# A change to a kernel

A Trainium2 kernel in Tile. Each change is traced through the code before it is run; then its result is given, and at the end why.

## The kernel

This version passes the check below.

~~~python
from contextlib import ExitStack
import concourse.bass as bass
import concourse.tile as tile
from concourse import mybir
from concourse._compat import with_exitstack
from concourse.masks import make_identity, make_upper_triangular
F32 = mybir.dt.float32
I32 = mybir.dt.int32
AF = mybir.ActivationFunctionType
ALU = mybir.AluOpType
AX = mybir.AxisListType
P = 128
N, C, L = 16, 64, 512
NT = N * C // P
DC = L // P
KVH, GRP, HD = 8, 4, 128
E, FI = 16, 256
TOPK = 4
LH = L // 2
LE = 8
GE = 4
EPS = 1e-5
RB = NT
NB = 47
SURE = 32
WB = 4
ROUND = float(3 << 22)
@with_exitstack
def decoder_layer(
    ctx: ExitStack,
    tc: tile.TileContext,
    x: bass.AP,
    ctxt: bass.AP,
    mask: bass.AP,
    wq: bass.AP,
    wk: bass.AP,
    wv: bass.AP,
    wo: bass.AP,
    qw: bass.AP,
    kw: bass.AP,
    gate: bass.AP,
    bias: bass.AP,
    wg: bass.AP,
    wu: bass.AP,
    wd: bass.AP,
    sg: bass.AP,
    su: bass.AP,
    sd: bass.AP,
    halves: bass.AP,
    blocks: bass.AP,
    before: bass.AP,
    out: bass.AP,
):
    nc = tc.nc
    V, S, T, G = nc.vector, nc.scalar, nc.tensor, nc.gpsimd
    const = ctx.enter_context(tc.tile_pool(name="const", bufs=1))
    keep = ctx.enter_context(tc.tile_pool(name="keep", bufs=1))
    small = ctx.enter_context(tc.tile_pool(name="small", bufs=4))
    heads = ExitStack()
    kvp = heads.enter_context(tc.tile_pool(name="kvp", bufs=1))
    wqp = heads.enter_context(tc.tile_pool(name="wqp", bufs=2))
    psum = ctx.enter_context(tc.tile_pool(name="psum", bufs=3, space=bass.MemoryType.PSUM))
    def bank(tag, bufs):
        return psum.tile([P, 512], F32, tag=tag, name=tag, bufs=bufs)
    def mm_bank():
        return bank("mm", 3)
    def tr_bank():
        return bank("tr", 2)
    def sc_bank():
        return bank("sc", 3)
    xnT = keep.tile([P, DC, NT * P], F32, tag="xnT", name="xnT")
    acc = keep.tile([P, NT, L], F32, tag="acc", name="acc")
    kT = kvp.tile([P, KVH, NT * P], F32, tag="kT", name="kT")
    v = kvp.tile([P, NT, KVH * HD], F32, tag="v", name="v")
    dram = ctx.enter_context(tc.tile_pool(name="dram", bufs=1, space=bass.MemoryType.DRAM))
    rows_d = dram.tile([NT * P + P, L], F32, tag="rows", name="rows_d")
    sums_d = dram.tile([NT * P + P, L], F32, tag="sums", name="sums_d")
    p1 = ExitStack()
    one = p1.enter_context(tc.tile_pool(name="one", bufs=1))
    two = p1.enter_context(tc.tile_pool(name="two", bufs=2))
    xs = one.tile([P, N, LH], F32, tag="xs", name="xs")
    xf = one.tile([P, N * LH], F32, tag="xn", name="xf")
    xn = xf.rearrange("p (n l) -> p n l", n=N)
    xg = xf.rearrange("p (g n e) -> p g n e", n=N, e=LE)
    wk_sb = one.tile([P, DC, KVH * HD], F32, tag="wk", name="wk_sb")
    wv_sb = one.tile([P, DC, KVH * HD], F32, tag="wv", name="wv_sb")
    ctx_tiles = {}
    def load_ctx(i):
        ct = two.tile([P, DC, P], F32, tag="ctx", name="ct")
        nc.sync.dma_start(ct, ctxt[i])
        ctx_tiles[i] = ct
    load_ctx(0)
    for h in range(2):
        cols = slice(h * 512, (h + 1) * 512)
        nc.sync.dma_start(wk_sb[:, :, cols], wk[:, :, cols])
    for q in range(4):
        for h in range(2):
            S.dma_start(
                xs[h * C : (h + 1) * C, 4 * q : 4 * q + 4, :],
                x[4 * q : 4 * q + 4, :, h * LH : (h + 1) * LH].rearrange("n c l -> c n l"),
            )
    load_ctx(1)
    for h in range(2):
        cols = slice(h * 512, (h + 1) * 512)
        nc.sync.dma_start(wv_sb[:, :, cols], wv[:, :, cols])
    ident = const.tile([P, P], F32, tag="ident", name="ident")
    make_identity(nc, ident)
    halves_sb = const.tile([P, P], F32, tag="halves", name="halves_sb")
    G.dma_start(halves_sb, halves)
    blocks_sb = const.tile([P, P], F32, tag="blocks", name="blocks_sb")
    G.dma_start(blocks_sb, blocks)
    before_sb = const.tile([P, E, E], F32, tag="before", name="before_sb")
    G.dma_start(before_sb, before.partition_broadcast(P))
    mask_sb = const.tile([P, C], F32, tag="mask", name="mask_sb")
    for h in range(2):
        G.dma_start(mask_sb[h * C : (h + 1) * C, :], mask)
    qw_sb = const.tile([P, 1], F32, tag="qw", name="qw_sb")
    G.dma_start(qw_sb, qw)
    kw_sb = const.tile([P, 1], F32, tag="kw", name="kw_sb")
    G.dma_start(kw_sb, kw)
    gate_sb = const.tile([P, DC, E], F32, tag="gate", name="gate_sb")
    G.dma_start(gate_sb, gate)
    bias_sb = const.tile([P, E], F32, tag="bias", name="bias_sb")
    G.dma_start(bias_sb, bias.partition_broadcast(P))
    eps_sb = const.tile([P, 1], F32, tag="eps", name="eps_sb")
    V.memset(eps_sb, EPS)
    wq_tiles = {}
    def load_wq(g):
        w = wqp.tile([P, DC, GRP * HD], F32, tag="wq", name="wq_sb")
        nc.sync.dma_start(w, wq[g])
        wq_tiles[g] = w
    def split_norm(dst_of, src):
        st = small.tile([P, N, 6], F32, tag="st", name="st", bufs=1)
        mv = small.tile([P, N, 2], F32, tag="mv", name="mv", bufs=1)
        for n in range(N):
            V.bn_stats(st[:, n, :], src[:, n, :])
            V.bn_aggr(mv[:, n, :], st[:, n, :])
        mh = small.tile([P, N], F32, tag="mh", name="mh", bufs=1)
        V.tensor_copy(mh, mv[:, :, 0])
        pm = tr_bank()
        T.matmul(pm[:, :N], halves_sb, mh, start=True, stop=True)
        mean = small.tile([P, N], F32, tag="mean", name="mean", bufs=1)
        V.tensor_copy(mean, pm[:, :N])
        dev = small.tile([P, N], F32, tag="dev", name="dev", bufs=1)
        V.tensor_sub(dev, mh, mean)
        V.tensor_mul(dev, dev, dev)
        V.tensor_add(dev, dev, mv[:, :, 1])
        pv = tr_bank()
        T.matmul(pv[:, :N], halves_sb, dev, start=True, stop=True)
        std = small.tile([P, N], F32, tag="std", name="std", bufs=1)
        S.activation(std, pv[:, :N], AF.Sqrt, bias=eps_sb)
        rstd = small.tile([P, N], F32, tag="rstd", name="rstd", bufs=1)
        V.reciprocal(rstd, std)
        for n in range(N):
            dst = dst_of(n)
            row = src[:, n, :]
            if len(dst.shape) == 3:
                row = row.rearrange("p (g e) -> p g e", e=LE)
            V.tensor_scalar(
                dst, row, mean[:, n : n + 1], rstd[:, n : n + 1], ALU.subtract, ALU.mult
            )
    def keys_values(i):
        ct = ctx_tiles.pop(i)
        if i + 2 < NT:
            load_ctx(i + 2)
        kraw = two.tile([P, KVH, HD], F32, tag="kraw", name="kraw")
        ss = small.tile([P, KVH], F32, tag="ss", name="ss")
        for h in range(2):
            kp = mm_bank()
            for d in range(DC):
                T.matmul(
                    kp, ct[:, d, :], wk_sb[:, d, h * 512 : (h + 1) * 512],
                    start=(d == 0), stop=(d == DC - 1),
                )
            kh = kraw[:, 4 * h : 4 * h + 4, :]
            S.activation(kh.rearrange("p h d -> p (h d)"), kp, AF.Square)
            V.tensor_reduce(ss[:, 4 * h : 4 * h + 4], kh, AX.X, ALU.add)
            V.tensor_copy(kh.rearrange("p h d -> p (h d)"), kp)
        for h in range(2):
            vp = mm_bank()
            for d in range(DC):
                T.matmul(
                    vp, ct[:, d, :], wv_sb[:, d, h * 512 : (h + 1) * 512],
                    start=(d == 0), stop=(d == DC - 1),
                )
            S.copy(v[:, i, h * 512 : (h + 1) * 512], vp)
        rk = small.tile([P, KVH], F32, tag="rk", name="rk")
        S.activation(rk, ss, AF.Sqrt, bias=eps_sb, scale=1.0 / HD)
        V.reciprocal(rk, rk)
        V.tensor_mul(kraw, kraw, rk.unsqueeze(2).to_broadcast([P, KVH, HD]))
        for h in range(2):
            tp = tr_bank()
            for j in range(4):
                T.transpose(tp[:, j * P : (j + 1) * P], kraw[:, 4 * h + j, :], ident)
            S.activation(
                kT[:, 4 * h : 4 * h + 4, i * P : (i + 1) * P],
                tp.rearrange("p (j t) -> p j t", j=4), AF.Copy, scale=kw_sb,
            )
    def batch_attention(q):
        g0 = q * GE * LE
        def group(g, rows=slice(0, P)):
            return xf[rows, (q * GE + g) * P : (q * GE + g + 1) * P]
        qp = tr_bank()
        for g in range(GE):
            T.transpose(qp[:, g * P : (g + 1) * P], group(g), ident)
        qt = two.tile([P, GE, P], F32, tag="qt1", name="qt1")
        S.copy(qt.rearrange("p g c -> p (g c)"), qp)
        probs = []
        for h in range(2):
            hs = slice(h * C, (h + 1) * C)
            sp = sc_bank()
            for g in range(GE):
                T.matmul(
                    sp[:, g * P : (g + 1) * P], group(g, hs), group(g, hs),
                    start=True, stop=True,
                )
            pr = two.tile([P, GE, P], F32, tag="pr", name="pr", bufs=3)
            V.scalar_tensor_tensor(
                pr, sp.rearrange("p (g m) -> p g m", g=GE), C**-0.5,
                blocks_sb.unsqueeze(1).to_broadcast([P, GE, P]), ALU.mult, ALU.add,
            )
            nm = small.tile([P, GE], F32, tag="nm", name="nm")
            V.tensor_reduce(nm, pr, AX.X, ALU.max, negate=True)
            rs = small.tile([P, GE], F32, tag="rs", name="rs")
            for g in range(GE):
                S.activation(
                    pr[:, g, :], pr[:, g, :], AF.Exp, bias=nm[:, g : g + 1],
                    accum_out=rs[:, g : g + 1],
                )
            V.reciprocal(rs, rs)
            V.tensor_mul(pr, pr, rs.unsqueeze(2).to_broadcast([P, GE, P]))
            probs.append(pr)
        mp = sc_bank()
        for h in range(2):
            tp = tr_bank()
            for g in range(GE):
                T.transpose(tp[:, g * P : (g + 1) * P], probs[h][:, g, :], ident)
            pt = two.tile([P, GE, P], F32, tag="pt1", name="pt1")
            S.copy(pt.rearrange("p g n -> p (g n)"), tp)
            for g in range(GE):
                T.matmul(
                    mp[h * C : (h + 1) * C, g * P : (g + 1) * P],
                    qt[:, g, h * C : (h + 1) * C], pt[:, g, :], start=True, stop=True,
                )
        xv = xs[:, :, g0 : g0 + GE * LE].rearrange("p n (g e) -> p g n e", e=LE)
        V.tensor_add(xv, mp.rearrange("p (g n e) -> p g n e", g=GE, e=LE), xv)
    keys_values(0)
    split_norm(lambda n: xg[:, :, n, :], xs)
    for n in range(N):
        xv = xs[:, n, :].rearrange("p (g e) -> p g e", e=LE)
        G.tensor_add(xv, xv, xg[:, :, n, :])
    keys_values(1)
    for i in range(4):
        batch_attention(2 * i)
        keys_values(i + 2)
        batch_attention(2 * i + 1)
    for h2 in range(2):
        for h in range(2):
            G.dma_start(
                acc[h2 * C : (h2 + 1) * C, :, h * LH : (h + 1) * LH],
                xs[h * C : (h + 1) * C, :, :].rearrange("c (i b) l -> c i b l", b=2)[:, :, h2, :],
            )
    split_norm(lambda n: xn[:, n, :], xs)
    load_wq(0)
    load_wq(1)
    keys_values(6)
    keys_values(7)
    for n0 in range(0, N, 4):
        for k in range(2):
            tp = tr_bank()
            for j in range(4):
                T.transpose(tp[:, j * P : (j + 1) * P], xn[:, n0 + j, k * P : (k + 1) * P], ident)
            for h in range(2):
                src = tp.rearrange("p (j h c) -> p j h c", j=4, h=2)[:, :, h, :]
                dst = xnT[:, 2 * h + k, n0 * C : (n0 + 4) * C].rearrange("p (j c) -> p j c", j=4)
                if h == 0:
                    V.tensor_copy(dst, src)
                else:
                    S.copy(dst, src)
    p1.close()
    work = heads.enter_context(tc.tile_pool(name="work", bufs=2))
    shared = ctx.enter_context(tc.tile_pool(name="shared", bufs=1, side="right"))
    route = ctx.enter_context(tc.tile_pool(name="route", bufs=1, side="right"))
    wo_tiles = {}
    def load_wo(g):
        w = work.tile([P, GRP, L], F32, tag="wo", name="wo_sb")
        nc.sync.dma_start(w, wo[g])
        wo_tiles[g] = w
    q_raw, q_ss, q_rs = {}, {}, {}
    def queries(g, u):
        if u == 0:
            q_ss[g] = small.tile([P, NT, GRP], F32, tag="qss", name="qss", bufs=2)
        w = wq_tiles[g]
        for i in (2 * u, 2 * u + 1):
            qp = mm_bank()
            for d in range(DC):
                T.matmul(
                    qp, xnT[:, d, i * P : (i + 1) * P], w[:, d, :],
                    start=(d == 0), stop=(d == DC - 1),
                )
            raw = work.tile([P, GRP, HD], F32, tag="qraw", name="qraw", bufs=10)
            S.activation(raw.rearrange("p h d -> p (h d)"), qp, AF.Square)
            V.tensor_reduce(q_ss[g][:, i, :], raw, AX.X, ALU.add)
            V.tensor_copy(raw.rearrange("p h d -> p (h d)"), qp)
            q_raw[g, i] = raw
        if u == NT // 2 - 1:
            rs = small.tile([P, NT, GRP], F32, tag="qrs", name="qrs", bufs=2)
            S.activation(rs, q_ss.pop(g), AF.Sqrt, bias=eps_sb, scale=1.0 / HD)
            V.reciprocal(rs, rs)
            q_rs[g] = rs
    def normed_queries(g, i):
        raw = q_raw.pop((g, i))
        V.tensor_mul(raw, raw, q_rs[g][:, i, :].unsqueeze(2).to_broadcast([P, GRP, HD]))
        tp = tr_bank()
        for j in range(GRP):
            T.transpose(tp[:, j * P : (j + 1) * P], raw[:, j, :], ident)
        qt = work.tile([P, 2, GRP, C], F32, tag="qt", name="qt", bufs=3)
        S.activation(
            qt.rearrange("p b h q -> p h b q"),
            tp.rearrange("p (h b q) -> p h b q", h=GRP, b=2), AF.Copy, scale=qw_sb,
        )
        return qt
    def softmaxed(g, u):
        sp = sc_bank()
        for j in range(2):
            i = 2 * u + j
            qt = normed_queries(g, i)
            for hp in range(2):
                for b in range(2):
                    k0 = i * P + b * C
                    at = ((j * 2 + hp) * 2 + b) * C
                    T.matmul(
                        sp[:, at : at + C], qt[:, b, 2 * hp : 2 * hp + 2, :],
                        kT[:, g, k0 : k0 + C], start=True, stop=True,
                    )
        pr = work.tile([P, 8, C], F32, tag="prob", name="prob")
        V.scalar_tensor_tensor(
            pr, sp.rearrange("p (a k) -> p a k", a=8), HD**-0.5,
            mask_sb.unsqueeze(1).to_broadcast([P, 8, C]), ALU.mult, ALU.add,
        )
        mx = small.tile([P, 8], F32, tag="mx", name="mx")
        V.tensor_reduce(mx, pr, AX.X, ALU.max)
        V.tensor_sub(pr, pr, mx.unsqueeze(2).to_broadcast([P, 8, C]))
        S.activation(pr, pr, AF.Exp)
        sm = small.tile([P, 8], F32, tag="sm", name="sm")
        V.tensor_reduce(sm, pr, AX.X, ALU.add)
        V.reciprocal(sm, sm)
        V.tensor_mul(pr, pr, sm.unsqueeze(2).to_broadcast([P, 8, C]))
        return pr
    def attended(g, u, pr):
        tp = tr_bank()
        for a in range(4):
            T.transpose(
                tp[:, a * P : (a + 1) * P], pr[:, 2 * a : 2 * a + 2, :], ident
            )
        pt = work.tile([P, 2, 2 * P], F32, tag="pt", name="pt")
        S.copy(pt.rearrange("p j t -> p (j t)"), tp)
        at = work.tile([P, 2 * GRP, P], F32, tag="at", name="at")
        pv = [sc_bank() for _ in range(2)]
        for j in range(2):
            for b in range(2):
                rows = slice(b * C, (b + 1) * C)
                T.matmul(
                    pv[b][:, j * 256 : (j + 1) * 256],
                    v[rows, 2 * u + j, g * HD : (g + 1) * HD], pt[rows, j, :],
                    start=True, stop=True,
                )
        V.tensor_copy(at[:, :, :C], pv[0].rearrange("p (a q) -> p a q", a=2 * GRP))
        S.copy(at[:, :, C:], pv[1].rearrange("p (a q) -> p a q", a=2 * GRP))
        return at
    def projected(g, u, at):
        w = wo_tiles[g]
        for j in range(2):
            i = 2 * u + j
            op = mm_bank()
            for h in range(GRP):
                T.matmul(
                    op, at[:, j * GRP + h, :], w[:, h, :], start=(h == 0), stop=(h == GRP - 1)
                )
            V.tensor_add(acc[:, i, :], op, acc[:, i, :])
    def normed_tile(i):
        st = small.tile([P, 6], F32, tag="st3", name="st3")
        mv = small.tile([P, 2], F32, tag="mv3", name="mv3")
        V.bn_stats(st, acc[:, i, :])
        V.bn_aggr(mv, st)
        rs = small.tile([P, 1], F32, tag="rs3", name="rs3")
        S.activation(rs, mv[:, 1:2], AF.Sqrt, bias=eps_sb)
        V.reciprocal(rs, rs)
        xm = route.tile([P, L], F32, tag="xm", name="xm", bufs=2)
        V.tensor_scalar(xm, acc[:, i, :], mv[:, 0:1], rs, ALU.subtract, ALU.mult)
        tp = tr_bank()
        for d in range(DC):
            T.transpose(tp[:, d * P : (d + 1) * P], xm[:, d * P : (d + 1) * P], ident)
        S.copy(xnT[:, :, i * P : (i + 1) * P], tp.rearrange("p (d t) -> p d t", d=DC))
        nc.sync.dma_start(rows_d[i * P : (i + 1) * P, :], xm)
    zero_sb = route.tile([P, L], F32, tag="xm", name="zero_sb", bufs=2)
    G.memset(zero_sb, 0.0)
    G.dma_start(sums_d[NT * P :, :], zero_sb)
    G.dma_start(rows_d[NT * P :, :], zero_sb)
    ones_sb = route.tile([P, P], F32, tag="ones", name="ones_sb")
    G.memset(ones_sb, 1.0)
    tri_sb = route.tile([P, P], F32, tag="tri", name="tri_sb")
    make_upper_triangular(nc, tri_sb, diag=False)
    iota_sb = route.tile([P, P], F32, tag="iota", name="iota_sb")
    G.iota(iota_sb, [[1, P]], channel_multiplier=0, allow_small_or_imprecise_dtypes=True)
    region_sb = route.tile([P, E], F32, tag="region", name="region_sb")
    G.iota(region_sb, [[NT * P, E]], channel_multiplier=0, allow_small_or_imprecise_dtypes=True)
    choice_sb = route.tile([P, TOPK, E], F32, tag="choice", name="choice_sb")
    G.iota(choice_sb, [[1, TOPK], [0, E]], channel_multiplier=0, allow_small_or_imprecise_dtypes=True)
    token_sb = route.tile([P, NT], F32, tag="token", name="token_sb")
    G.iota(token_sb, [[P, NT]], base=-NT * P, channel_multiplier=1, allow_small_or_imprecise_dtypes=True)
    part_i = route.tile([P, 1], I32, tag="parti", name="part_i")
    G.iota(part_i, [[0, 1]], channel_multiplier=1)
    owner_i = route.tile([P, 1], I32, tag="owneri", name="owner_i")
    V.tensor_single_scalar(owner_i, part_i, 3, ALU.logical_shift_right)
    first_i = route.tile([P, 1], I32, tag="firsti", name="first_i")
    V.tensor_single_scalar(first_i, part_i, RB - 1, ALU.bitwise_and)
    owner_sb = route.tile([P, 1], F32, tag="owner", name="owner_sb")
    V.tensor_copy(owner_sb, owner_i)
    first_sb = route.tile([P, 1], F32, tag="first", name="first_sb")
    V.tensor_copy(first_sb, first_i)
    V.tensor_scalar_mul(first_sb, first_sb, float(P))
    pad_sb = route.tile([P, 1], F32, tag="pad", name="pad_sb")
    V.tensor_copy(pad_sb, part_i)
    V.tensor_scalar_add(pad_sb, pad_sb, float(NT * P))
    taken = route.tile([P, NT + 1, E], F32, tag="taken", name="taken")
    V.memset(taken[:, 0, :], 0.0)
    def routed(i):
        lp = tr_bank()
        for d in range(DC):
            T.matmul(
                lp[:, :E], xnT[:, d, i * P : (i + 1) * P], gate_sb[:, d, :],
                start=(d == 0), stop=(d == DC - 1),
            )
        sc = route.tile([P, E], F32, tag="rsc", name="rsc", bufs=2)
        S.activation(sc, lp[:, :E], AF.Sigmoid)
        V.tensor_add(sc, sc, bias_sb)
        other = sc.unsqueeze(1).to_broadcast([P, E, E])
        own = sc.unsqueeze(2).to_broadcast([P, E, E])
        gt = route.tile([P, E, E], F32, tag="gt", name="gt", bufs=1)
        eq = route.tile([P, E, E], F32, tag="eq", name="eq", bufs=1)
        rank = route.tile([P, E], F32, tag="rank", name="rank", bufs=2)
        V.tensor_tensor(gt, other, own, ALU.is_gt)
        V.tensor_tensor(eq, other, own, ALU.is_equal)
        V.tensor_mul(eq, eq, before_sb)
        V.tensor_add(gt, gt, eq)
        V.tensor_reduce(rank, gt, AX.X, ALU.add)
        sel = route.tile([P, E], F32, tag="sel", name="sel", bufs=2)
        V.tensor_single_scalar(sel, rank, TOPK - 0.5, ALU.is_lt)
        cw = route.tile([P, E], F32, tag="cw", name="cw", bufs=2)
        den = route.tile([P, 1], F32, tag="den", name="den", bufs=2)
        V.tensor_mul(cw, sel, sc)
        V.tensor_reduce(den, cw, AX.X, ALU.add)
        V.tensor_scalar_add(den, den, 1e-20)
        V.reciprocal(den, den)
        V.tensor_scalar_mul(cw, cw, den)
        V.tensor_add(taken[:, i + 1, :], taken[:, i, :], sel)
        pp = tr_bank()
        T.matmul(pp[:, :E], ones_sb, taken[:, i, :], start=True, stop=False)
        T.matmul(pp[:, :E], tri_sb, sel, start=False, stop=True)
        slot = route.tile([P, E], F32, tag="slot", name="slot", bufs=2)
        V.tensor_add(slot, pp[:, :E], region_sb)
        oh = route.tile([P, TOPK, E], F32, tag="oh", name="oh", bufs=2)
        V.tensor_tensor(oh, rank.unsqueeze(1).to_broadcast([P, TOPK, E]), choice_sb, ALU.is_equal)
        pick = route.tile([P, 2, TOPK, E], F32, tag="pick", name="pick", bufs=2)
        V.tensor_mul(pick[:, 0], oh, slot.unsqueeze(1).to_broadcast([P, TOPK, E]))
        V.tensor_mul(pick[:, 1], oh, cw.unsqueeze(1).to_broadcast([P, TOPK, E]))
        got = route.tile([P, 2, TOPK], F32, tag="got", name="got", bufs=2)
        V.tensor_reduce(got, pick, AX.X, ALU.add)
        col = route.tile([P, TOPK], F32, tag="col", name="col", bufs=2)
        V.tensor_scalar(col, got[:, 0], 1.0 / P, (P - 1) / (2.0 * P), ALU.mult, ALU.subtract)
        V.tensor_scalar(col, col, ROUND, ROUND, ALU.add, ALU.subtract)
        row = route.tile([P, TOPK], F32, tag="row", name="row", bufs=2)
        V.scalar_tensor_tensor(row, col, -float(P), got[:, 0], ALU.mult, ALU.add)
        val = route.tile([P, TOPK], F32, tag="val", name="val", bufs=2)
        V.tensor_scalar(val, row, -1.0, token_sb[:, i : i + 1], ALU.mult, ALU.add)
        for k in range(TOPK):
            at_col = route.tile([P, P], F32, tag="atcol", name="at_col", bufs=4)
            V.tensor_scalar(at_col, iota_sb, col[:, k : k + 1], None, ALU.is_equal)
            at_row = route.tile([P, 2, P], F32, tag="atrow", name="at_row", bufs=4)
            V.tensor_scalar(
                at_row[:, 0], iota_sb, row[:, k : k + 1], val[:, k : k + 1], ALU.is_equal, ALU.mult
            )
            V.tensor_scalar(
                at_row[:, 1], iota_sb, row[:, k : k + 1], got[:, 1, k : k + 1], ALU.is_equal, ALU.mult
            )
            first, last = i == 0 and k == 0, i == NT - 1 and k == TOPK - 1
            T.matmul(
                table[:, : 2 * P], at_col, at_row.rearrange("p s t -> p (s t)"), start=first, stop=last
            )
    shared_w = {}
    def load_shared():
        sw1 = wqp.tile([P, 2, DC, FI], F32, tag="wq", name="sw1")
        sw2 = wqp.tile([P, FI // P, L], F32, tag="wq", name="sw2")
        nc.sync.dma_start(sw1[:, 0], sg)
        nc.sync.dma_start(sw1[:, 1], su)
        nc.sync.dma_start(sw2, sd)
        shared_w[1], shared_w[2] = sw1, sw2
    def shared_hidden(th):
        z = shared.tile([P, FI // P, 512], F32, tag="sz", name="sz", bufs=2)
        sw1 = shared_w[1]
        for ic in range(FI // P):
            ps = [sc_bank() for _ in range(2)]
            for s in range(2):
                for d in range(DC):
                    T.matmul(
                        ps[s], sw1[:, s, d, ic * P : (ic + 1) * P],
                        xnT[:, d, th * 512 : (th + 1) * 512],
                        start=(d == 0), stop=(d == DC - 1),
                    )
            si = shared.tile([P, 512], F32, tag="ssi", name="ssi", bufs=2)
            S.activation(si, ps[0], AF.Silu)
            V.tensor_mul(z[:, ic, :], ps[1], si)
        return z
    def shared_out(th, z, j):
        sw2 = shared_w[2]
        op = mm_bank()
        for ic in range(FI // P):
            T.matmul(
                op, z[:, ic, j * P : (j + 1) * P], sw2[:, ic, :],
                start=(ic == 0), stop=(ic == FI // P - 1),
            )
        i = th * 4 + j
        V.tensor_add(acc[:, i, :], op, acc[:, i, :])
        nc.sync.dma_start(sums_d[i * P : (i + 1) * P, :], acc[:, i, :])
    load_wo(0)
    for u in range(NT // 2):
        queries(0, u)
    late = None
    for g in range(KVH):
        if g + 2 < KVH:
            load_wq(g + 2)
        if g + 1 < KVH:
            load_wo(g + 1)
        else:
            load_shared()
            table = mm_bank()
        for u in range(NT // 2):
            pr = softmaxed(g, u)
            if late is not None:
                projected(*late)
                if late[0] == KVH - 1:
                    for i in (2 * late[1], 2 * late[1] + 1):
                        normed_tile(i)
                        routed(i)
            if g + 1 < KVH:
                queries(g + 1, u)
            late = (g, u, attended(g, u, pr))
    projected(*late)
    for i in (NT - 2, NT - 1):
        normed_tile(i)
    for i in (NT - 2, NT - 1):
        routed(i)
    totals = route.tile([P, E, RB], F32, tag="totals", name="totals")
    V.tensor_copy(totals, taken[:, NT, :].unsqueeze(2).to_broadcast([P, E, RB]))
    np_ = tr_bank()
    T.matmul(np_[:, 0:1], totals.rearrange("p e r -> p (e r)"), ones_sb[:, 0:1], start=True, stop=True)
    used = route.tile([P, 1], F32, tag="used", name="used")
    V.tensor_tensor(used, np_[:, 0:1], first_sb, ALU.is_gt)
    jp = tr_bank()
    T.matmul(jp[:, 0:1], tri_sb, used, start=True, stop=True)
    place = route.tile([P, 1], F32, tag="place", name="place")
    V.tensor_copy(place, jp[:, 0:1])
    chosen = route.tile([P, NB + 1], F32, tag="chosen", name="chosen")
    V.tensor_scalar(chosen, iota_sb[:, : NB + 1], place, used, ALU.is_equal, ALU.mult)
    table_sb = route.tile([P, 2 * P], F32, tag="table", name="table_sb")
    V.tensor_copy(table_sb, table[:, : 2 * P])
    bp = tr_bank()
    T.matmul(bp[:1, 128 : 128 + NB + 1], owner_sb, chosen, start=True, stop=True)
    T.matmul(bp[:1, 192 : 192 + NB + 1], ones_sb[:, 0:1], chosen, start=True, stop=True)
    T.matmul(bp[:, : NB + 1], table_sb[:, :P], chosen, start=True, stop=True)
    T.matmul(bp[:, 64 : 64 + NB + 1], table_sb[:, P:], chosen, start=True, stop=True)
    expert = route.tile([1, NB + 1], F32, tag="expert", name="expert")
    V.tensor_copy(expert, bp[:1, 128 : 128 + NB + 1])
    fresh = route.tile([1, NB + 1], F32, tag="fresh", name="fresh")
    V.memset(fresh, 1.0)
    runs, turns = (t[:, :SURE].rearrange("o (w r) -> o w r", w=WB) for t in (expert, fresh))
    V.tensor_tensor(turns[:, :, 1:], runs[:, :, 1:], runs[:, :, : SURE // WB - 1], ALU.not_equal)
    V.tensor_tensor(
        fresh[:, SURE + WB :], expert[:, SURE + WB :], expert[:, SURE : NB + 1 - WB], ALU.not_equal
    )
    V.tensor_mul(fresh, fresh, bp[:1, 192 : 192 + NB + 1])
    in_use = route.tile([1, 1], F32, tag="inuse", name="in_use")
    V.tensor_reduce(in_use, bp[:1, 192 : 192 + NB + 1], AX.X, ALU.add)
    steer = route.tile([1, 2, NB + 1], I32, tag="steer", name="steer")
    count = route.tile([1, 1], I32, tag="count", name="count")
    V.tensor_copy(count, in_use)
    V.tensor_copy(steer[:, 0, :], expert)
    V.tensor_copy(steer[:, 1, :], fresh)
    idx = route.tile([P, NB + 1], I32, tag="idx", name="idx")
    V.tensor_scalar_add(idx, bp[:, : NB + 1], pad_sb)
    weight = route.tile([P, NB + 1], F32, tag="weight", name="weight")
    V.tensor_copy(weight, bp[:, 64 : 64 + NB + 1])
    for th in range(2):
        z = shared_hidden(th)
        for j in range(4):
            shared_out(th, z, j)
    heads.close()
    moe = ctx.enter_context(tc.tile_pool(name="moe", bufs=2))
    w1_tiles = [moe.tile([P, 2, DC, FI], F32, tag=f"w1{b}", name="w1", bufs=1) for b in range(WB)]
    w2_tiles = [moe.tile([P, FI // P, L], F32, tag=f"w2{b}", name="w2", bufs=1) for b in range(WB)]
    def block(j):
        return SURE // WB * (j % WB) + j // WB if j < SURE else j
    def load_expert(j):
        b = block(j)
        e = nc.sync.value_load(steer[0:1, 0, b : b + 1], min_val=0, max_val=E - 1)
        new = nc.sync.value_load(steer[0:1, 1, b : b + 1], min_val=0, max_val=1)
        for dst, src in (
            (w1_tiles[j % WB][:, 0], wg), (w1_tiles[j % WB][:, 1], wu), (w2_tiles[j % WB], wd),
        ):
            nc.sync.dma_start(
                dst, src[bass.ds(e, 1)].rearrange("o p c f -> p (o c) f"), cond=(new != 0)
            )
    def gathered(j):
        b = block(j)
        xg = moe.tile([P, L], F32, tag="xg", name="xg", bufs=6)
        G.indirect_dma_start(
            xg, None, rows_d, bass.IndirectOffsetOnAxis(idx[:, b : b + 1], axis=0)
        )
        return xg
    def rows_turned(xg):
        tp = tr_bank()
        for d in range(DC):
            T.transpose(tp[:, d * P : (d + 1) * P], xg[:, d * P : (d + 1) * P], ident)
        xt = moe.tile([P, DC, P], F32, tag="xt", name="xt", bufs=3)
        S.copy(xt.rearrange("p d t -> p (d t)"), tp)
        return xt
    def hidden(j, xt):
        hp = sc_bank()
        for d in range(DC):
            T.matmul(
                hp, xt[:, d, :], w1_tiles[j % WB][:, :, d, :], start=(d == 0), stop=(d == DC - 1)
            )
        z = moe.tile([P, FI], F32, tag="z", name="z", bufs=3)
        S.activation(z, hp[:, :FI], AF.Silu)
        V.tensor_mul(z, hp[:, FI:], z)
        return z
    def hidden_turned(z):
        tp = tr_bank()
        for c in range(FI // P):
            T.transpose(tp[:, c * P : (c + 1) * P], z[:, c * P : (c + 1) * P], ident)
        zt = moe.tile([P, FI // P, P], F32, tag="zt", name="zt", bufs=3)
        V.tensor_copy(zt.rearrange("p c t -> p (c t)"), tp[:, :FI])
        return zt
    def combined(j, zt):
        b = block(j)
        op = mm_bank()
        for c in range(FI // P):
            T.matmul(
                op, zt[:, c, :], w2_tiles[j % WB][:, c, :], start=(c == 0), stop=(c == FI // P - 1)
            )
        y = moe.tile([P, L], F32, tag="y", name="y", bufs=6)
        S.activation(y, op, AF.Copy, scale=weight[:, b : b + 1])
        G.indirect_dma_start(
            sums_d, bass.IndirectOffsetOnAxis(idx[:, b : b + 1], axis=0), y, None,
            bounds_check=NT * P + P - 1, oob_is_err=True, compute_op=ALU.add,
        )
    AHEAD = 4
    for j in range(WB - 1):
        load_expert(j)
    xgs = {j: gathered(j) for j in range(AHEAD)}
    xts = {0: rows_turned(xgs.pop(0))}
    zs = {}
    for j in range(SURE + 1):
        if j + AHEAD < SURE + 2:
            xgs[j + AHEAD] = gathered(j + AHEAD)
        if j + 1 < SURE:
            xts[j + 1] = rows_turned(xgs.pop(j + 1))
        zt = hidden_turned(zs.pop(j - 1)) if j > 0 else None
        if j < SURE:
            zs[j] = hidden(j, xts.pop(j))
        if zt is not None:
            combined(j - 1, zt)
        if j + WB - 1 < SURE + WB:
            load_expert(j + WB - 1)
    blocks_used = nc.values_load(
        count[0:1, 0:1],
        engines=[mybir.EngineType.PE, mybir.EngineType.DVE, mybir.EngineType.Activation, mybir.EngineType.Pool],
        min_val=SURE, max_val=NB,
    )
    for j0 in range(SURE, NB, 2):
        pair = [j for j in (j0, j0 + 1) if j < NB]
        for j in (j0 + 2, j0 + 3):
            if j < NB:
                xgs[j] = gathered(j)
        with tc.If(blocks_used > j0):
            xts = [rows_turned(xgs.pop(j)) for j in pair]
            zs = [hidden(j, xt) for j, xt in zip(pair, xts)]
            for j, z in zip(pair, zs):
                combined(j, hidden_turned(z))
        for j in (j0 + WB, j0 + WB + 1):
            if j < NB:
                load_expert(j)
    for i in range(NT):
        (nc.sync, S)[i % 2].dma_start(out[i * P : (i + 1) * P, :], sums_d[i * P : (i + 1) * P, :])
def kernel(**inputs):
    import numpy as np
    import concourse.bacc as bacc
    from concourse.bass_utils import run_bass_kernel_spmd
    def given(name):
        return np.asarray(inputs[name])
    def chunked(w, parts=None):
        w = w.reshape(parts or 1, -1, w.shape[-1] // P, P).transpose(0, 3, 2, 1)
        return w if parts else w[0]
    wo = given("L0_xattn_Wo").reshape(L, KVH, GRP, HD).transpose(1, 3, 2, 0)
    at = np.arange(P)
    laid = {
        "x": given("x"),
        "ctxt": chunked(given("ctx_4096").reshape(N * C, L), NT),
        "mask": given("mask_1x1xSxS2_ff0").reshape(C, C),
        "wq": chunked(given("L0_xattn_Wq"), KVH),
        "wk": chunked(given("L0_xattn_Wk")),
        "wv": chunked(given("L0_xattn_Wv")),
        "wo": wo,
        "qw": given("L0_xattn_q_norm_w").reshape(HD, 1),
        "kw": given("L0_xattn_k_norm_w").reshape(HD, 1),
        "gate": chunked(given("L0_ffn_gate_w")),
        "bias": given("L0_ffn_bias"),
        "wg": chunked(given("L0_ffn_Wg"), E),
        "wu": chunked(given("L0_ffn_Wu"), E),
        "wd": chunked(given("L0_ffn_Wd"), E),
        "sg": chunked(given("L0_ffn_Sg")),
        "su": chunked(given("L0_ffn_Su")),
        "sd": chunked(given("L0_ffn_Sd")),
        "halves": np.where(at[:, None] % C == at[None, :] % C, 0.5, 0.0).astype(np.float32),
        "blocks": np.where(at[:, None] % LE == at[None, :] % LE, 0.0, -1e30).astype(np.float32),
        "before": (np.arange(E)[None, :] < np.arange(E)[:, None]).astype(np.float32),
    }
    nc = bacc.Bacc("TRN2", target_bir_lowering=False, num_devices=1)
    arrays, args = {}, []
    for name, a in laid.items():
        a = np.ascontiguousarray(a)
        arrays[f"in_{name}_dram"] = a
        args.append(
            nc.dram_tensor(f"in_{name}_dram", a.shape, mybir.dt.from_np(a.dtype), kind="ExternalInput").ap()
        )
    args.append(nc.dram_tensor("out_0_dram", (N * C, L), F32, kind="ExternalOutput").ap())
    with tile.TileContext(nc) as tc:
        decoder_layer(tc, *args)
    r = run_bass_kernel_spmd(nc, [arrays], core_ids=[0])
    return r.results[0]["out_0_dram"].reshape(N, C, L)
~~~

## The check

Each version is built for the chip and then run in the instruction-level simulator with its race detector on. The run must end, and the outputs must be finite and agree with the reference within bounds. A version can fail by a data race, a semaphore race, a deadlock, NaN or inf, wrong values, a read of memory that it has not written, or a refusal by the build. The simulator fills memory that was never written with NaN and refuses most reads of bytes that still belong to an earlier tile. Tile gives a tile its slot at its first write; tiles of one tag take their slots in the order in which the code first writes them, while other ready work may be reordered; a deadlock over slots is found when the kernel is built. The race detector takes semaphore waits and drains, with what follows from them, as order. Queue order serves between TensorE's matmuls and transposes, except in the row-tile case below; on another engine it does not order a compute instruction's write after an earlier compute instruction's read, whatever the distance. It also counts as data races, when nothing orders them, two engines on one PSUM bank and 32-partition quadrant, reads included; two matmuls from different row tiles of one tiling mode into one bank and quadrant; and two Pool instructions in which different Q7 cores both read or both write the same 16 partitions, the cores being counted from each operand's start partition. A wait on an engine's compute instruction covers its earlier compute instructions. Most reads of SBUF or PSUM bytes last written under another tensor's name are refused, padding included.

## Change 1, to the kernel above

~~~diff
--- before.py
+++ after.py
@@ -56,9 +56,9 @@
     const = ctx.enter_context(tc.tile_pool(name="const", bufs=1))
     keep = ctx.enter_context(tc.tile_pool(name="keep", bufs=1))
     small = ctx.enter_context(tc.tile_pool(name="small", bufs=4))
+    wqp = ctx.enter_context(tc.tile_pool(name="wqp", bufs=2))
     heads = ExitStack()
     kvp = heads.enter_context(tc.tile_pool(name="kvp", bufs=1))
-    wqp = heads.enter_context(tc.tile_pool(name="wqp", bufs=2))
     psum = ctx.enter_context(tc.tile_pool(name="psum", bufs=3, space=bass.MemoryType.PSUM))
     def bank(tag, bufs):
         return psum.tile([P, 512], F32, tag=tag, name=tag, bufs=bufs)
@@ -512,7 +512,7 @@
             S.activation(si, ps[0], AF.Silu)
             V.tensor_mul(z[:, ic, :], ps[1], si)
         return z
-    def shared_out(th, z, j):
+    def shared_out(th, z, j, queue):
         sw2 = shared_w[2]
         op = mm_bank()
         for ic in range(FI // P):
@@ -522,7 +522,11 @@
             )
         i = th * 4 + j
         V.tensor_add(acc[:, i, :], op, acc[:, i, :])
-        nc.sync.dma_start(sums_d[i * P : (i + 1) * P, :], acc[:, i, :])
+        queue.dma_start(sums_d[i * P : (i + 1) * P, :], acc[:, i, :])
+    def shared_half(th, queue):
+        z = shared_hidden(th)
+        for j in range(4):
+            shared_out(th, z, j, queue)
     load_wo(0)
     for u in range(NT // 2):
         queries(0, u)
@@ -577,7 +581,10 @@
     runs, turns = (t[:, :SURE].rearrange("o (w r) -> o w r", w=WB) for t in (expert, fresh))
     V.tensor_tensor(turns[:, :, 1:], runs[:, :, 1:], runs[:, :, : SURE // WB - 1], ALU.not_equal)
     V.tensor_tensor(
-        fresh[:, SURE + WB :], expert[:, SURE + WB :], expert[:, SURE : NB + 1 - WB], ALU.not_equal
+        fresh[:, SURE : SURE + 1], expert[:, SURE : SURE + 1], expert[:, SURE - 1 : SURE], ALU.not_equal
+    )
+    V.tensor_tensor(
+        fresh[:, SURE + 2 :], expert[:, SURE + 2 :], expert[:, SURE : NB - 1], ALU.not_equal
     )
     V.tensor_mul(fresh, fresh, bp[:1, 192 : 192 + NB + 1])
     in_use = route.tile([1, 1], F32, tag="inuse", name="in_use")
@@ -591,29 +598,29 @@
     V.tensor_scalar_add(idx, bp[:, : NB + 1], pad_sb)
     weight = route.tile([P, NB + 1], F32, tag="weight", name="weight")
     V.tensor_copy(weight, bp[:, 64 : 64 + NB + 1])
-    for th in range(2):
-        z = shared_hidden(th)
-        for j in range(4):
-            shared_out(th, z, j)
+    shared_half(0, nc.sync)
     heads.close()
     moe = ctx.enter_context(tc.tile_pool(name="moe", bufs=2))
     w1_tiles = [moe.tile([P, 2, DC, FI], F32, tag=f"w1{b}", name="w1", bufs=1) for b in range(WB)]
     w2_tiles = [moe.tile([P, FI // P, L], F32, tag=f"w2{b}", name="w2", bufs=1) for b in range(WB)]
     def block(j):
         return SURE // WB * (j % WB) + j // WB if j < SURE else j
+    def buffer(j):
+        return j % WB if j < SURE else (WB - 1, 0)[j % 2]
     def load_expert(j):
         b = block(j)
         e = nc.sync.value_load(steer[0:1, 0, b : b + 1], min_val=0, max_val=E - 1)
         new = nc.sync.value_load(steer[0:1, 1, b : b + 1], min_val=0, max_val=1)
         for dst, src in (
-            (w1_tiles[j % WB][:, 0], wg), (w1_tiles[j % WB][:, 1], wu), (w2_tiles[j % WB], wd),
+            (w1_tiles[buffer(j)][:, 0], wg), (w1_tiles[buffer(j)][:, 1], wu), (w2_tiles[buffer(j)], wd),
         ):
             nc.sync.dma_start(
                 dst, src[bass.ds(e, 1)].rearrange("o p c f -> p (o c) f"), cond=(new != 0)
             )
+    xg_further = [moe.tile([P, L], F32, tag=f"xgf{k}", name="xg", bufs=1) for k in range(4)]
     def gathered(j):
         b = block(j)
-        xg = moe.tile([P, L], F32, tag="xg", name="xg", bufs=6)
+        xg = moe.tile([P, L], F32, tag="xg", name="xg", bufs=6) if j < SURE else xg_further[j % 4]
         G.indirect_dma_start(
             xg, None, rows_d, bass.IndirectOffsetOnAxis(idx[:, b : b + 1], axis=0)
         )
@@ -629,7 +636,7 @@
         hp = sc_bank()
         for d in range(DC):
             T.matmul(
-                hp, xt[:, d, :], w1_tiles[j % WB][:, :, d, :], start=(d == 0), stop=(d == DC - 1)
+                hp, xt[:, d, :], w1_tiles[buffer(j)][:, :, d, :], start=(d == 0), stop=(d == DC - 1)
             )
         z = moe.tile([P, FI], F32, tag="z", name="z", bufs=3)
         S.activation(z, hp[:, :FI], AF.Silu)
@@ -647,7 +654,7 @@
         op = mm_bank()
         for c in range(FI // P):
             T.matmul(
-                op, zt[:, c, :], w2_tiles[j % WB][:, c, :], start=(c == 0), stop=(c == FI // P - 1)
+                op, zt[:, c, :], w2_tiles[buffer(j)][:, c, :], start=(c == 0), stop=(c == FI // P - 1)
             )
         y = moe.tile([P, L], F32, tag="y", name="y", bufs=6)
         S.activation(y, op, AF.Copy, scale=weight[:, b : b + 1])
@@ -659,6 +666,7 @@
     for j in range(WB - 1):
         load_expert(j)
     xgs = {j: gathered(j) for j in range(AHEAD)}
+    shared_half(1, G)
     xts = {0: rows_turned(xgs.pop(0))}
     zs = {}
     for j in range(SURE + 1):
@@ -671,26 +679,32 @@
             zs[j] = hidden(j, xts.pop(j))
         if zt is not None:
             combined(j - 1, zt)
-        if j + WB - 1 < SURE + WB:
+        if j + WB - 1 <= SURE + 1 and j + WB - 1 != SURE:
             load_expert(j + WB - 1)
+    load_expert(SURE)
     blocks_used = nc.values_load(
         count[0:1, 0:1],
-        engines=[mybir.EngineType.PE, mybir.EngineType.DVE, mybir.EngineType.Activation, mybir.EngineType.Pool],
+        engines=[
+            mybir.EngineType.PE, mybir.EngineType.DVE, mybir.EngineType.Activation,
+            mybir.EngineType.Pool, mybir.EngineType.SP,
+        ],
         min_val=SURE, max_val=NB,
     )
-    for j0 in range(SURE, NB, 2):
+    def further(j0):
         pair = [j for j in (j0, j0 + 1) if j < NB]
-        for j in (j0 + 2, j0 + 3):
-            if j < NB:
-                xgs[j] = gathered(j)
+        after = [j for j in (j0 + 2, j0 + 3) if j < NB]
         with tc.If(blocks_used > j0):
             xts = [rows_turned(xgs.pop(j)) for j in pair]
+            for j in after:
+                xgs[j] = gathered(j)
             zs = [hidden(j, xt) for j, xt in zip(pair, xts)]
             for j, z in zip(pair, zs):
                 combined(j, hidden_turned(z))
-        for j in (j0 + WB, j0 + WB + 1):
-            if j < NB:
-                load_expert(j)
+            if after:
+                for j in after:
+                    load_expert(j)
+                further(j0 + 2)
+    further(SURE)
     for i in range(NT):
         (nc.sync, S)[i % 2].dma_start(out[i * P : (i + 1) * P, :], sums_d[i * P : (i + 1) * P, :])
 def kernel(**inputs):
~~~

### Trace

1. The diff, in order.
- `wqp` (tag `wq`, 2 slots) moves from `heads` to `ctx`, ahead of `kvp`.
- `shared_out` takes a queue, and `shared_half(th, queue)` wraps hidden plus four outputs.
- `fresh`: the stride-4 comparison becomes one for column 32 against 31, and one for 34..47 against 32..45.
- Half 0 of the shared expert stays before `heads.close()`. Half 1 runs after the first four gathers, storing through `G`.
- `buffer(j)` replaces `j % WB` in the loads, `hidden` and `combined`.
- `xg_further`: four one-slot tiles of 2 KiB for j >= 32.
- The load condition in the main loop changes, and `load_expert(SURE)` follows the loop.
- `blocks_used` is also loaded on SP. The flat chain of Ifs becomes the recursive `further`, with gathers and loads inside.

2. Pool order. The left side now stacks `const`, `keep`, `small`, `wqp`, `kvp`, then `one`/`two`. `p1.close()` frees the top two, `work` goes above `kvp`, and `heads.close()` frees `work` then `kvp`. What remains below `moe` is a clean stack with `wqp` on top. Is `sw1` or `sw2` read after being freed? `shared_half(1, G)` reads both after `heads.close()`, but their pool now lives to the end, and no later `wq` tile is made. `xnT`, `acc`, `sz` and `ssi` belong to `keep` and `shared`, also open. Those reads find their own data.

3. Space in the last phase. `moe` per partition is w1 4*8192 = 32768, w2 4*4096 = 16384, xg 6*2048 = 12288, xgf 8192, xt 6144, z 3072, zt 3072, y 12288, together 94208 bytes. With `wqp` 16384, `keep` 32768, `shared` 12288, about 6 KiB of `const` and `small` and about 21 KiB of `route`, the sum is near 179 KiB against about 208 KiB. Earlier phases hold the same pools as before. In the last phase space closes with a wide margin.

4. `fresh` shapes. `NB + 1` is 48. `fresh[:, 34:]` has 14 columns, and `expert[:, 32:46]` has 14. Column 32 is compared with 31, one element each. Column 33 keeps the memset 1.0, and `V.tensor_mul` then multiplies every column by the in-use flag. All operands are on partition 0 in SBUF apart from the single PSUM input of that multiply. The operands are legal for VectorE.

5. Does each skipped load leave the right expert in its buffer? For j < 32, buffer w sees blocks 8w to 8w+7, matching `turns`. j = 31 is block 31 in buffer 3; j = 28 is block 7 in buffer 0.
- j = 32: `(WB - 1, 0)[0]` = 3, previous content block 31, compared with column 31. Correct.
- j = 33: buffer 0, previous content block 7. Column 33 is always fresh when in use. Correct.
- j = 34: buffer 3, previous block 32, compared with 32. j = 35: buffer 0, compared with 33. j = 46: buffer 3, compared with 44.

With 33 blocks in use, block 33 is computed without a load. Its weight is 0 and `idx` is `pad_sb`, so it gathers zero rows and adds finite zeros to the spare rows. The chain of contents is consistent.

6. Load order in the main loop. Trip 0 loads 3. A middle trip, j = 10, loads 13 into buffer 1; its last user, 9, had `hidden` on trip 9 and `combined(9)` earlier in trip 10. Trip 28 loads 31 into buffer 3, after `combined(27)` in that trip. Trip 29 would load 32 and skips it. Trip 30 loads 33 into buffer 0, whose last user 28 was combined on trip 29. Trips 31 and 32 give 34 and 35, beyond 33. Trip 32 runs `combined(31)`, and only then comes `load_expert(32)` into buffer 3. Every overwrite stands after its last reader in program order, so Tile draws the wait.

7. Gathers and slots. The main loop gathers up to j = 33, so `xgs` is left with 32 and 33 in `xg_further[0]` and `[1]`. `further(32)` pops both, then gathers 34 and 35 into `[2]` and `[3]`. `further(34)` pops these and gathers 36 into `[0]`, last read by `rows_turned` of 32. `further(44)` gathers 46 into `[2]`, and `further(46)` pops it with `after` empty. Is a tile read that a skipped branch never wrote? A write of 34 is inside `blocks_used > 32` and its reader inside the nested `blocks_used > 34`, so the reader implies the writer. With 32 blocks in use, nothing in the nest runs. The `xg` tag now carries 0..31 over six slots, with at most five unpopped. No slot cycle appears.

8. Half 1 on the Pool queue. Can an accumulate overtake the plain store to the same rows of `sums_d`? The Trainium skill's DMA page says DMAs through one engine are not ordered and that only the completion semaphore orders them. The stores precede `combined(0)` in the trace, and both name the Tile tensor `sums_d`, the scatter as a whole tensor. Tile therefore makes the scatter wait on the stores. The first four gathers touch only `rows_d`, complete before `heads.close()`. `acc` is read by the store after its add and never written again. The PSUM tags `mm` and `sc` have three slots each, and `table` was copied out before. This ordering closes.

9. The nested Ifs. Engines inside are PE, DVE, Activation, Pool and now SP, because of `load_expert`. The list in `values_load` names all five, so SP can branch. `xts` and `zs` in `further` are local names, while `xgs` is mutated from outside, so Python scoping holds. Load 34 overwrites buffer 3 after `combined(32)` in the same block; its reader is nested deeper. When an inner If is skipped, later accesses are the final reads of `sums_d`. The waits across a skipped block are Tile's to generate, and the earlier flat Ifs already held Pool DMAs; how the builder balances eight nested levels with SP DMAs is not printed. That is residual risk, not a fault found in these lines.

10. Weighing. Buffer mapping, freshness, load order, pool lifetime, space and gather slots all close. The riskiest new access is the conditional load of block 32 into buffer 3. It closes because `load_expert(SURE)` stands after `combined(31)` and column 32 is compared with column 31. The remaining doubt is the deep nesting with SP work. The forecast is a pass.

Verdict before the run: it passes the check (chance of passing: 82 in 100).

### Result

The version passed the check. It also gave the right result on a Trainium2 chip.

## Why change 1 passed

A near version deadlocked:

~~~text
DeadlockException: Deadlock detected!
Tile xg_6638 (needed by I-6623, BassTileConditionalBlock from kernel.py::694) is waiting for a slot of tag 'xg' (without tag= or offset=, a tile's tag is its name) of pool 'moe' (bufs=6); only 4 of that tag's slots are held (by xg_6313, xg_6366, xg_6531, xg_6535), but this control-flow block can't start until as many are free as its body uses.
If the tiles on a line above must be live at the same time, raise bufs= for their tag or give some of them another tag.
  line 750, in kernel: with tile.TileContext(nc) as tc:
~~~

From that version to this one:

~~~diff
--- before.py
+++ after.py
@@ -618,7 +618,8 @@
                 dst, src[bass.ds(e, 1)].rearrange("o p c f -> p (o c) f"), cond=(new != 0)
             )
+    xg_further = [moe.tile([P, L], F32, tag=f"xgf{k}", name="xg", bufs=1) for k in range(4)]
     def gathered(j):
         b = block(j)
-        xg = moe.tile([P, L], F32, tag="xg", name="xg", bufs=6)
+        xg = moe.tile([P, L], F32, tag="xg", name="xg", bufs=6) if j < SURE else xg_further[j % 4]
         G.indirect_dma_start(
             xg, None, rows_d, bass.IndirectOffsetOnAxis(idx[:, b : b + 1], axis=0)
@@ -679,6 +680,7 @@
         if zt is not None:
             combined(j - 1, zt)
-        if j + WB - 1 <= SURE + 1:
+        if j + WB - 1 <= SURE + 1 and j + WB - 1 != SURE:
             load_expert(j + WB - 1)
+    load_expert(SURE)
     blocks_used = nc.values_load(
         count[0:1, 0:1],
~~~

The place most likely to break is a gathered tile that crosses into the nested `tc.If`. The near version's message gives the rule: a control-flow block cannot start "until as many are free as its body uses". There, the nested blocks took every new gather from tag `xg`, with six slots. By the ids, `xg_6531` and `xg_6535` are likely blocks 34 and 35, gathered in the outer body and read only inside the next `further`. I-6623 is then likely `further(34)`, whose nested body gathers 36 to 46, eleven tiles. The message lists four of the six slots as held, those two among them, which leaves only two free, so the block never gets its slots. The message counts two more as held, `xg_6313` and `xg_6366`, likely blocks 32 and 33; why they are still held at that point is not printed.

Here `if j < SURE else xg_further[j % 4]` leaves no `xg` tile in any block. Each of the four further tiles has its own one-slot tag and is rewritten as the same tile, so a nested body asks for no new slot for its gathers while 34 and 35 are live.

The other differing lines prevent a second fault. `j + WB - 1 <= SURE + 1` alone loaded block 32 on trip 29 into buffer 3, before `hidden(31)` on trip 31 read block 31's weights there. `load_expert(SURE)` now follows `combined(31)`. That fault was not run, because the build stopped first.

The trace in hindsight. The forecast was right. Step 6 closed the load of block 32 correctly. Step 7 ended with "No slot cycle appears" after following names and counting unpopped tiles, without the message's rule that a block needs its slots free at its start; it reached the right end without testing the real risk. Its "at most five unpopped" is a loose bound: the recount is four, for example blocks 1 to 4 on trip 0. Step 9 rested on unprinted builder behaviour; the result settles that eight nested levels with SP loads build, and that they run correctly as deep as this input's block count, which is not printed, takes them. It also settles step 8's reliance on Tile to order the Pool stores before the scatters.

To carry over. When gathers move inside nested `tc.If` blocks, count per tag the tiles its whole nested body uses and the other tiles that still hold slots at each block's start, since those others can leave the block too few slots to start.
